# First full version of the fused attention, LayerNorm and FFN block kernel: five hand-synchronised engine programs with a software-pipelined block loop and split-fp16 FFN matmuls

A Trainium2 kernel in raw Bass, reviewed for correctness before it was run.

## The reference

~~~python
import numpy as np
import jax
import jax.numpy as jnp
def _softmax(x, axis=-1):
    return jax.nn.softmax(x, axis=axis)
def _gelu(x):
    return jax.nn.gelu(x, approximate=True)
def _silu(x):
    return jax.nn.silu(x)
def _sigmoid(x):
    return jax.nn.sigmoid(x)
def _layernorm(x, axis=-1, eps=1e-5):
    m = jnp.mean(x, axis=axis, keepdims=True)
    v = jnp.var(x, axis=axis, keepdims=True)
    return (x - m) / jnp.sqrt(v + eps)
def _scatter_add(tgt, idx, src, axis=0):
    return tgt.at[idx].add(src)
def _segment_sum(src, seg, n):
    return jax.ops.segment_sum(src, seg, n)
kernel_name = 'mk_conv_seq_d1_conv_nhwc512_2b4920'
def setup_inputs(seed: int = 0):
    np.random.seed(seed)
    _w = jnp.asarray
    def _rec_inputs():
        import jax
        import jax.numpy as jnp
        _gk = jax.random.key(seed)
        x = -0.0002928 + 1 * jax.random.normal(jax.random.fold_in(_gk, 1), (512, 4, 4, 512), jnp.float32)
        return x
    x = _rec_inputs()
    def _L0_conv_setup():
        import jax, jax.numpy as jnp
        import numpy as np
        import math
        NH = 8
        EPS = 1e-05
        def _pe(S, D):
            pos = jnp.arange(S, dtype=jnp.float32)[:, None]
            div = jnp.exp(jnp.arange(0, D, 2, dtype=jnp.float32) * (-math.log(10000.0) / D))
            ang = pos * div
            pe = jnp.zeros((S, D), jnp.float32)
            pe = pe.at[:, 0::2].set(jnp.sin(ang)).at[:, 1::2].set(jnp.cos(ang))
            return pe
        def _ln(x, g, b):
            m = x.mean(-1, keepdims=True)
            v = ((x - m) ** 2).mean(-1, keepdims=True)
            return (x - m) / jnp.sqrt(v + EPS) * g + b
        key = jax.random.key(seed)
        ks = jax.random.split(key, 6)
        S, H, W, D, dff = (512, 4, 4, 512, 2048)
        x = jax.random.normal(ks[0], (S, H, W, D), jnp.float32)
        s = 1.0 / math.sqrt(D)
        Wq = jax.random.normal(ks[1], (D, D), jnp.float32) * s
        Wfc = jax.random.normal(ks[2], (D, D), jnp.float32) * s
        W1 = jax.random.normal(ks[3], (dff, D), jnp.float32) * s
        b1 = jnp.zeros((dff,), jnp.float32)
        W2 = jax.random.normal(ks[4], (D, dff), jnp.float32) * (1.0 / math.sqrt(dff))
        b2 = jnp.zeros((D,), jnp.float32)
        g1 = jnp.ones((D,), jnp.float32)
        be1 = jnp.zeros((D,), jnp.float32)
        g2 = jnp.ones((D,), jnp.float32)
        be2 = jnp.zeros((D,), jnp.float32)
        return dict(x=x, Wq=Wq, Wfc=Wfc, W1=W1, b1=b1, W2=W2, b2=b2, g1=g1, be1=be1, g2=g2, be2=be2)
    _L0_conv_all = _L0_conv_setup()
    _L0_conv_in = {k: v for k, v in _L0_conv_all.items() if k in ('Wq', 'Wfc', 'W1', 'b1', 'W2', 'b2', 'g1', 'be1', 'g2', 'be2', )}
    del _L0_conv_all
    return {
        "x": x,
        "L0_conv_Wq": _L0_conv_in["Wq"],
        "L0_conv_Wfc": _L0_conv_in["Wfc"],
        "L0_conv_W1": _L0_conv_in["W1"],
        "L0_conv_b1": _L0_conv_in["b1"],
        "L0_conv_W2": _L0_conv_in["W2"],
        "L0_conv_b2": _L0_conv_in["b2"],
        "L0_conv_g1": _L0_conv_in["g1"],
        "L0_conv_be1": _L0_conv_in["be1"],
        "L0_conv_g2": _L0_conv_in["g2"],
        "L0_conv_be2": _L0_conv_in["be2"],
    }
def reference(x, L0_conv_Wq, L0_conv_Wfc, L0_conv_W1, L0_conv_b1, L0_conv_W2, L0_conv_b2, L0_conv_g1, L0_conv_be1, L0_conv_g2, L0_conv_be2):
    import jax
    import jax.numpy as jnp
    def _L0_conv_ref(x, Wq, Wfc, W1, b1, W2, b2, g1, be1, g2, be2):
        import jax, jax.numpy as jnp
        import numpy as np
        import math
        NH = 8
        EPS = 1e-05
        def _pe(S, D):
            pos = jnp.arange(S, dtype=jnp.float32)[:, None]
            div = jnp.exp(jnp.arange(0, D, 2, dtype=jnp.float32) * (-math.log(10000.0) / D))
            ang = pos * div
            pe = jnp.zeros((S, D), jnp.float32)
            pe = pe.at[:, 0::2].set(jnp.sin(ang)).at[:, 1::2].set(jnp.cos(ang))
            return pe
        def _ln(x, g, b):
            m = x.mean(-1, keepdims=True)
            v = ((x - m) ** 2).mean(-1, keepdims=True)
            return (x - m) / jnp.sqrt(v + EPS) * g + b
        S, H, Wd, D = x.shape
        depth = D // NH
        q = x @ Wq.T + _pe(S, D)[:, None, None, :]
        q5 = jnp.swapaxes(q.reshape(H, Wd, S, NH, depth), 2, 3)
        k_t = jnp.swapaxes(q5, 3, 4)
        scale = 1.0 / math.sqrt(depth)
        bmm_qk = jnp.einsum('hwink,hwijm->hwinm', q5 * scale, k_t)
        qk = jax.nn.softmax(bmm_qk, axis=-1)
        qk = jnp.einsum('hwink,hwijm->hwinm', qk, k_t)
        attn_weights = jax.nn.softmax(qk, axis=-1)
        out = jnp.einsum('hwijk,hwikn->hwijn', attn_weights, q5)
        attn_out = out.reshape(S, H, Wd, NH * depth) @ Wfc.T
        o1 = _ln(x + attn_out, g1, be1)
        ffn = jax.nn.relu(o1 @ W1.T + b1) @ W2.T + b2
        return _ln(o1 + ffn, g2, be2)
    def _gn(v, G=32, eps=1e-5):
        B_, H_, W_, C_ = v.shape
        g = v.reshape(B_, H_, W_, G, C_ // G)
        m = jnp.mean(g, axis=(1, 2, 4), keepdims=True)
        s = jnp.var(g, axis=(1, 2, 4), keepdims=True)
        return ((g - m) / jnp.sqrt(s + eps)).reshape(v.shape)
    def _ln_c(v, eps=1e-6):
        m = jnp.mean(v, axis=-1, keepdims=True)
        s = jnp.var(v, axis=-1, keepdims=True)
        return (v - m) / jnp.sqrt(s + eps)
    def _ln_t(v, eps=1e-5):
        m = jnp.mean(v, axis=-1, keepdims=True)
        s = jnp.var(v, axis=-1, keepdims=True)
        return (v - m) / jnp.sqrt(s + eps)
    def _to_tokens(v):
        B_, H_, W_, C_ = v.shape
        return v.reshape(B_, H_ * W_, C_)
    def _from_tokens(t, like):
        return t.reshape(like.shape)
    x = _L0_conv_ref(x, L0_conv_Wq, L0_conv_Wfc, L0_conv_W1, L0_conv_b1, L0_conv_W2, L0_conv_b2, L0_conv_g1, L0_conv_be1, L0_conv_g2, L0_conv_be2)
    return x
_drawn_inputs = setup_inputs
def setup_inputs(seed=0):
    import zlib
    import numpy as np
    out = dict(_drawn_inputs(seed))
    spreads = {'L0_conv_b1': (0.0, 0.1),
     'L0_conv_b2': (0.0, 0.1),
     'L0_conv_g1': (1.0, 0.2),
     'L0_conv_be1': (0.0, 0.1),
     'L0_conv_g2': (1.0, 0.2),
     'L0_conv_be2': (0.0, 0.1)}
    factors = {}
    for name, (base, spread) in spreads.items():
        noise = np.random.default_rng([zlib.crc32(name.encode()), seed]).standard_normal(out[name].shape)
        drawn = base * np.exp(spread * noise) if base else spread * noise
        out[name] = jnp.asarray(drawn.astype(out[name].dtype))
    for name, factor in factors.items():
        out[name] = (out[name] * factor).astype(out[name].dtype)
    return out
~~~

## The kernel

A first version; none has passed the check yet.

The kernel runs the whole layer over 16 blocks of 512 tokens. It uses the fact that the reference's einsums reduce attention to one softmax over per-token head sums, so each block and head yields a single output vector shared by 64 tokens. The FFN weights, its input and its hidden values are scaled by powers of two and split into fp16 high and low halves, with three products standing in for an fp32 matmul. While the FFN of block b runs, the attention and first LayerNorm of block b+1 are interleaved into its sixteen hidden steps, with explicit semaphores ordering the engines.

~~~python
import concourse.bass as bass
from concourse import mybir
from contextlib import ExitStack
D = 512
DFF = 2048
NH = 8
DEPTH = D // NH
TB = 512
NB = 16
P = 128
NT = TB // P
NC = D // P
NJ = DFF // P
SPB = TB // 16
EPS = 1e-5
def conv_seq_kernel(nc, x, wq, wqT, wfcT, w1T, b1, w2T, b2, g1, be1, g2, be2, pe, pe_r, masks, out):
    f32 = mybir.dt.float32
    f16 = mybir.dt.float16
    u32 = mybir.dt.uint32
    ALU = mybir.AluOpType
    ACT = mybir.ActivationFunctionType
    AX = mybir.AxisListType
    x_v = x.rearrange("(b p t) f -> b p (t f)", p=P, t=NT)
    out_v = out.rearrange("(b p t) f -> b p (t f)", p=P, t=NT)
    pe_v = pe.rearrange("(b s) f -> b s f", s=SPB)
    w1_v = w1T.rearrange("(c p) (q n) -> q p c n", p=P, q=4)
    w2_v = w2T.rearrange("(q j p) n -> q p j n", p=P, q=4)
    ctx = ExitStack()
    with ctx:
        def sb(name, shape, dt=f32):
            return ctx.enter_context(nc.sbuf_tensor(name, shape, dt))
        def pb(name):
            return ctx.enter_context(nc.psum_tensor(name, [P, 512], f32))
        def sem(name):
            return ctx.enter_context(nc.semaphore(name))
        w1hi = sb("w1hi", [P, NC, DFF], f16)
        w1lo = sb("w1lo", [P, NC, DFF], f16)
        w2 = sb("w2", [P, 2, NJ, D], f16)
        w2hi, w2lo = w2[:, 0], w2[:, 1]
        wqT_sb = sb("wqT_sb", [P, NC, D])
        wrB = sb("wrB", [P, NH, D])
        wfcS = sb("wfcS", [P, D])
        g1B = sb("g1B", [P, D])
        addB = sb("addB", [P, D])
        g2B = sb("g2B", [P, D])
        be2B = sb("be2B", [P, D])
        masks_sb = sb("masks_sb", [P, 3 * P + SPB])
        ident = masks_sb[:, 0:P]
        fold = masks_sb[:, P:2 * P]
        ones = masks_sb[:, 2 * P:3 * P]
        ind = masks_sb[:, 3 * P:3 * P + SPB]
        peR = sb("peR", [P, NB, NH])
        cols = sb("cols", [P, NJ + 2 * NC])
        colsS = sb("colsS", [P, NJ + 2 * NC])
        b1S = colsS[:, 0:NJ]
        g1S = colsS[:, NJ:NJ + NC]
        be1S = colsS[:, NJ + NC:NJ + 2 * NC]
        xb = sb("xb", [P, 2, NT, D])
        peb = sb("peb", [SPB, 2, D])
        yz = sb("yz", [P, NT, D])
        o1b = sb("o1b", [P, 2, NT, D])
        y2 = sb("y2", [P, NT, D])
        o1f = sb("o1f", [P, 2, TB])
        o1hi = sb("o1hi", [P, 2, NC, TB], f16)
        o1lo = sb("o1lo", [P, 2, NC, TB], f16)
        hf = sb("hf", [P, 2, TB])
        hhi = sb("hhi", [P, 2, TB], f16)
        hlo = sb("hlo", [P, 2, TB], f16)
        scr = sb("scr", [P, D])
        rr = sb("rr", [P, NT, NH])
        rp = sb("rp", [P, NT, NH])
        rs = sb("rs", [P, NT, NH])
        ee = sb("ee", [P, 2, NT, NH])
        es = sb("es", [P, 2, NH])
        rmx = sb("rmx", [P, NH])
        mxB = sb("mxB", [P, NH])
        xbT = sb("xbT", [P, NC, NH])
        zT = sb("zT", [SPB, NH])
        rden = sb("rden", [P, NH])
        ocx = sb("ocx", [P, NH, 16])
        bn = sb("bn", [P, 2, NT, 6])
        mv = sb("mv", [P, 2, NT, 2])
        var_eps = sb("var_eps", [P, 2, NT])
        rstd = sb("rstd", [P, 2, NT])
        nmr = sb("nmr", [P, 2, NT])
        half = sb("half", [P, NT])
        wmx = sb("wmx", [P, 16])
        amx = sb("amx", [P, 4])
        amxB = sb("amxB", [P, 4])
        bnd = sb("bnd", [P, 8])
        pw = sb("pw", [P, 4])
        sc = sb("sc", [P, 4])
        isc = sb("isc", [P, 4])
        cc = sb("cc", [P, 4])
        c1 = cc[:, 1:2]
        c2 = cc[:, 2:3]
        w1_st = w2[:, :, :, :].rearrange("p a j n -> p (a j n)").bitcast(f32).rearrange(
            "p (q c n) -> p q c n", q=4, c=NC)
        wq_st = y2
        wfc_st = o1b[:, 1]
        w2_st = [y2[:, :, :], o1b[:, 1]]
        be1_st = o1f[:, 0, :]
        b2_st = o1f[:, 1, :]
        acc = [pb(f"acc{t}") for t in range(NT)]
        hps = [pb(f"hps{t}") for t in range(2)]
        aux = [pb(f"aux{t}") for t in range(2)]
        dma_x = [sem("dma_x0"), sem("dma_x1")]
        dma_small, dma_wq, dma_wqT, dma_wfc = sem("dma_small"), sem("dma_wq"), sem("dma_wqT"), sem("dma_wfc")
        dma_w1 = [sem(f"dma_w1_{q}") for q in range(4)]
        dma_w2 = [sem(f"dma_w2_{q}") for q in range(2)]
        dma_out = sem("dma_out")
        wr_ready, wrB_ready, wfc_ready, wfcS_ready = sem("wr_ready"), sem("wrB_ready"), sem("wfc_ready"), sem("wfcS_ready")
        consts_set = sem("consts_set")
        w1_max, w2_max, small_max, max_all, max2_all = sem("w1_max"), sem("w2_max"), sem("small_max"), sem("max_all"), sem("max2_all")
        bound_ready, scale_step, scales_ready = sem("bound_ready"), sem("scale_step"), sem("scales_ready")
        w2_scale = sem("w2_scale")
        w1hi_ready, w1lo_ready, w2hi_ready, w2lo_ready = sem("w1hi_ready"), sem("w1lo_ready"), sem("w2hi_ready"), sem("w2lo_ready")
        addB_ready = sem("addB_ready")
        ffn1_done, ffn2_done = sem("ffn1_done"), sem("ffn2_done")
        hhi_ready, hf_ready, hlo_ready = sem("hhi_ready"), sem("hf_ready"), sem("hlo_ready")
        r_ready, rp_ready, rmx_ready, mx_ready, rs_ready = sem("r_ready"), sem("rp_ready"), sem("rmx_ready"), sem("mx_ready"), sem("rs_ready")
        e_ready, es_ready = sem("e_ready"), sem("es_ready")
        xbar_done, xbar_copied, o_done, ocx_ready, ao_done = sem("xbar_done"), sem("xbar_copied"), sem("o_done"), sem("ocx_ready"), sem("ao_done")
        y_ready, bn_ready, mv_ready, z_ready, zT_done = sem("y_ready"), sem("bn_ready"), sem("mv_ready"), sem("z_ready"), sem("zT_done")
        var_ready, rstd_ready = sem("var_ready"), sem("rstd_ready")
        o1hi_ready, o1f_ready, o1lo_ready = sem("o1hi_ready"), sem("o1f_ready"), sem("o1lo_ready")
        o1g_ready, o1b_ready = sem("o1g_ready"), sem("o1b_ready")
        y2_ready, bn2_ready, mv2_ready = sem("y2_ready"), sem("bn2_ready"), sem("mv2_ready")
        ln2_step, z2_ready, z2g_ready, out_ready = sem("ln2_step"), sem("z2_ready"), sem("z2g_ready"), sem("out_ready")
        block = ctx.enter_context(nc.Block())
        @block.sync
        def _(sp):
            def load_x(b, slot):
                sp.dma_start(xb[:, slot].rearrange("p t f -> p (t f)"), x_v[b]).then_inc(dma_x[slot], 16)
                sp.dma_start(peb[:, slot, :], pe_v[b]).then_inc(dma_x[slot], 16)
            sp.dma_start(wq_st[:, :, :], wq.rearrange("(c p) n -> p c n", p=P)).then_inc(dma_wq, 16)
            load_x(0, 0)
            for q in range(4):
                sp.dma_start(w1_st[:, q], w1_v[q]).then_inc(dma_w1[q], 16)
            load_x(1, 1)
            sp.wait_ge(wr_ready, NH)
            sp.wait_ge(wfc_ready, 1)
            for n in range(8):
                if 2 <= n < 6:
                    sp.wait_ge(w2_max, n - 1)
                if n >= 6:
                    sp.wait_ge(w2_max, 4)
                    sp.wait_ge(w2hi_ready, n - 5)
                    sp.wait_ge(w2lo_ready, n - 5)
                sp.dma_start(w2_st[n % 2], w2_v[n % 4]).then_inc(dma_w2[n % 2], 16)
            def block_io(b, slot, more):
                if more:
                    sp.wait_ge(y_ready, NT * (b + 1))
                    load_x(b + 2, slot)
                sp.wait_ge(out_ready, NT * (b + 1))
                sp.dma_start(out_v[b], y2[:, :, :].rearrange("p t f -> p (t f)")).then_inc(dma_out, 16)
            with nc.sync.Fori(0, NB // 2 - 1) as i:
                for par in range(2):
                    block_io(2 * i + par, par, True)
            for par in range(2):
                block_io(NB - 2 + par, par, False)
            sp.wait_ge(dma_out, 16 * NB)
        @block.gpsimd
        def _(pool):
            RMAX = bass.bass_isa.ReduceOp.max
            pool.memset(half[:, :], -0.5).then_inc(consts_set, 1)
            pool.memset(ocx[:, :, :], 0.0).then_inc(consts_set, 1)
            def token_max(n):
                pool.wait_ge(rmx_ready, n + 1)
                if not isinstance(n, int) or n > 0:
                    pool.wait_ge(rs_ready, n)
                pool.partition_all_reduce(mxB[:, :], rmx[:, :], P, RMAX).then_inc(mx_ready, 1)
            def inv_std(k, mv_sem, n):
                pool.wait_ge(mv_sem, NT * (n + 1))
                pool.tensor_scalar(var_eps[:, k], mv[:, k, :, 1], EPS, None, ALU.add).then_inc(var_ready, 1)
            def ln1(n, slot):
                inv_std(0, mv_ready, n)
                pool.wait_ge(var_ready, ln_count(n, 0) + 1)
                pool.tensor_tensor(rstd[:, 0], var_eps[:, 0], half[:, :], ALU.pow).then_inc(rstd_ready, 1)
                for t in range(NT):
                    pool.wait_ge(z_ready, NT * n + t + 1)
                    if t == 0 and (not isinstance(n, int) or n >= 2):
                        pool.wait_ge(y2_ready, NT * n)
                    if t == 0 and isinstance(n, int) and n == 0:
                        pool.wait_ge(addB_ready, 1)
                    pool.tensor_tensor(o1b[:, slot, t], yz[:, t], g1B[:, :], ALU.mult).then_inc(o1g_ready, 1)
                    pool.wait_ge(o1g_ready, NT * n + t + 1)
                    pool.tensor_tensor(o1b[:, slot, t], o1b[:, slot, t], addB[:, :], ALU.add).then_inc(o1b_ready, 1)
            def ln2(b):
                inv_std(1, mv2_ready, b)
                pool.wait_ge(var_ready, ln_count(b, 1) + 1)
                pool.tensor_tensor(rstd[:, 1], var_eps[:, 1], half[:, :], ALU.pow).then_inc(ln2_step, 1)
                pool.wait_ge(ln2_step, 3 * b + 1)
                pool.tensor_tensor(nmr[:, 1], mv[:, 1, :, 0], rstd[:, 1], ALU.mult).then_inc(ln2_step, 1)
                pool.wait_ge(ln2_step, 3 * b + 2)
                pool.tensor_scalar(nmr[:, 1], nmr[:, 1], -1.0, None, ALU.mult).then_inc(ln2_step, 1)
                pool.wait_ge(ln2_step, 3 * b + 3)
                for t in range(NT):
                    pool.tensor_scalar(y2[:, t], y2[:, t], rstd[:, 1, t:t + 1], nmr[:, 1, t:t + 1],
                                       ALU.mult, ALU.add).then_inc(z2_ready, 1)
                    pool.wait_ge(z2_ready, NT * b + t + 1)
                    pool.tensor_tensor(y2[:, t], y2[:, t], g2B[:, :], ALU.mult).then_inc(z2g_ready, 1)
                    pool.wait_ge(z2g_ready, NT * b + t + 1)
                    pool.tensor_tensor(y2[:, t], y2[:, t], be2B[:, :], ALU.add).then_inc(out_ready, 1)
            def ln_count(n, k):
                if k == 0:
                    return 2 * n - 1 if not isinstance(n, int) or n > 0 else 0
                return 2 * (n + 1) if not isinstance(n, int) or n < NB - 1 else 2 * n + 1
            pool.wait_ge(consts_set, 2)
            pool.wait_ge(w1_max, 5)
            pool.partition_all_reduce(amxB[:, 0:2], amx[:, 0:2], P, RMAX).then_inc(max_all, 1)
            token_max(0)
            ln1(0, 0)
            pool.wait_ge(w2_max, 5)
            pool.partition_all_reduce(amxB[:, 2:3], amx[:, 2:3], P, RMAX).then_inc(max2_all, 1)
            with nc.gpsimd.Fori(0, NB // 2 - 1) as i:
                for par in range(2):
                    token_max(2 * i + par + 1)
                    ln1(2 * i + par + 1, 1 - par)
                    ln2(2 * i + par)
            token_max(NB - 1)
            ln1(NB - 1, 1)
            ln2(NB - 2)
            ln2(NB - 1)
        @block.scalar
        def _(act):
            act.dma_start(masks_sb[:, :], masks).then_inc(dma_small, 16)
            act.dma_start(peR[:, :, :], pe_r.rearrange("p (b h) -> p b h", b=NB)).then_inc(dma_small, 16)
            for dst, src in ((g1B[:, :], g1), (be1_st, be1), (b2_st, b2), (g2B[:, :], g2), (be2B[:, :], be2)):
                act.dma_start(dst, src.unsqueeze(0).broadcast_to([P, D])).then_inc(dma_small, 16)
            with nc.allow_non_contiguous_dma(reason="small columns"):
                act.dma_start(cols[:, 0:NJ], b1.rearrange("(j p) -> p j", p=P)).then_inc(dma_small, 16)
                act.dma_start(cols[:, NJ:NJ + NC], g1.rearrange("(j p) -> p j", p=P)).then_inc(dma_small, 16)
                act.dma_start(cols[:, NJ + NC:NJ + 2 * NC], be1.rearrange("(j p) -> p j", p=P)).then_inc(dma_small, 16)
            act.dma_start(wqT_sb[:, :, :], wqT.rearrange("(c p) n -> p c n", p=P)).then_inc(dma_wqT, 16)
            act.dma_start(wfc_st, wfcT.rearrange("(c p) n -> p c n", p=P)).then_inc(dma_wfc, 16)
            banks = acc + hps + aux
            for h in range(NH):
                act.wait_ge(wr_ready, h + 1)
                act.activation(wrB[:, h], banks[h][:, :], ACT.Copy).then_inc(wrB_ready, 1)
            act.wait_ge(wfc_ready, 1)
            act.activation(wfcS[:, :], acc[0][:, :], ACT.Copy).then_inc(wfcS_ready, 1)
            def exp_scores(n, slot):
                act.wait_ge(rs_ready, n + 1)
                if not isinstance(n, int) or n >= 2:
                    act.wait_ge(xbar_done, n - 1)
                act.activation(ee[:, slot], rs[:, :, :], ACT.Exp).then_inc(e_ready, 1)
            def o1_chunk(n, slot, c):
                act.wait_ge(zT_done, NC * n + c + 1)
                act.activation(o1hi[:, slot, c], aux[c % 2][:, :], ACT.Identity,
                               bias=be1S[:, c:c + 1], scale=g1S[:, c:c + 1]).then_inc(o1hi_ready, 1)
                if c >= 2 or not isinstance(n, int) or n > 0:
                    act.wait_ge(o1lo_ready, NC * n + c - 1)
                act.activation(o1f[:, c % 2], aux[c % 2][:, :], ACT.Identity,
                               bias=be1S[:, c:c + 1], scale=g1S[:, c:c + 1]).then_inc(o1f_ready, 1)
            def hidden(g, j):
                s = j % 2
                act.wait_ge(ffn1_done, g + 1)
                if not isinstance(g, int) or g >= 2:
                    act.wait_ge(ffn2_done, g - 1)
                act.activation(hhi[:, s], hps[s][:, :], ACT.Relu,
                               bias=b1S[:, j:j + 1], scale=c1).then_inc(hhi_ready, 1)
                if not isinstance(g, int) or g >= 2:
                    act.wait_ge(hlo_ready, g - 1)
                act.activation(hf[:, s], hps[s][:, :], ACT.Relu,
                               bias=b1S[:, j:j + 1], scale=c1).then_inc(hf_ready, 1)
            exp_scores(0, 0)
            act.wait_ge(scales_ready, 1)
            for q in range(4):
                act.activation(w1hi[:, :, q * D:(q + 1) * D], w1_st[:, q], ACT.Copy,
                               scale=sc[:, 0:1]).then_inc(w1hi_ready, 1)
            for c in range(NC):
                o1_chunk(0, 0, c)
            hidden(0, 0)
            act.wait_ge(w2_scale, 1)
            act.wait_ge(w1lo_ready, 4)
            for q in range(4):
                act.wait_ge(dma_w2[q % 2], 16 * (3 + q // 2))
                act.activation(w2hi[:, 4 * q:4 * q + 4], w2_st[q % 2], ACT.Copy,
                               scale=sc[:, 3:4]).then_inc(w2hi_ready, 1)
            def block_steps(b, slot, front):
                for j in range(NJ):
                    if front or j < NJ - 1:
                        hidden(NJ * b + j + 1, (j + 1) % NJ)
                    if front and j == 6:
                        exp_scores(b + 1, 1 - slot)
                    if front and j in (13, 14):
                        for c in (0, 1) if j == 13 else (2, 3):
                            o1_chunk(b + 1, 1 - slot, c)
            with nc.scalar.Fori(0, NB // 2 - 1) as i:
                for par in range(2):
                    block_steps(2 * i + par, par, True)
            block_steps(NB - 2, 0, True)
            block_steps(NB - 1, 1, False)
        @block.vector
        def _(dve):
            def scores(n, slot, lo, hi):
                if lo == 0:
                    dve.wait_ge(dma_x[slot], 32 * (n // 2 + 1) if isinstance(n, int) else 16 * (n + (2 - slot)))
                for i in range(lo, hi):
                    t, h = i // NH, i % NH
                    dve.scalar_tensor_tensor(scr[:, :], xb[:, slot, t], 1.0, wrB[:, h], ALU.mult, ALU.mult,
                                             accum_out=rr[:, t, h:h + 1]).then_inc(r_ready, 1)
            def scores_max(n):
                dve.wait_ge(r_ready, NT * NH * (n + 1))
                dve.tensor_tensor(rp[:, :, :], rr[:, :, :], peR[:, n, :].unsqueeze(1).broadcast_to([P, NT, NH]),
                                  ALU.add).then_inc(rp_ready, 1)
                dve.wait_ge(rp_ready, n + 1)
                dve.tensor_reduce(rmx[:, :], rp[:, :, :].rearrange("p t h -> p h t"), AX.X,
                                  ALU.max).then_inc(rmx_ready, 1)
            def scores_shift(n):
                dve.wait_ge(mx_ready, n + 1)
                if not isinstance(n, int) or n > 0:
                    dve.wait_ge(e_ready, n)
                dve.tensor_tensor(rs[:, :, :], rp[:, :, :], mxB[:, :].unsqueeze(1).broadcast_to([P, NT, NH]),
                                  ALU.subtract).then_inc(rs_ready, 1)
            def exp_sum(n, slot):
                dve.wait_ge(e_ready, n + 1)
                dve.tensor_reduce(es[:, slot], ee[:, slot].rearrange("p t h -> p h t"), AX.X,
                                  ALU.add).then_inc(es_ready, 1)
            def xbar_out(n):
                dve.wait_ge(xbar_done, n + 1)
                if not isinstance(n, int) or n > 0:
                    dve.wait_ge(o_done, n)
                dve.tensor_copy(xbT[:, :, :], aux[0][:, 0:NC * NH].rearrange("p (c h) -> p c h", c=NC)).then_inc(xbar_copied, 1)
                dve.tensor_copy(zT[:, :], aux[0][0:SPB, 32:40]).then_inc(xbar_copied, 1)
                dve.reciprocal(rden[:, :], aux[0][:, 40:48]).then_inc(xbar_copied, 1)
            def head_rows(n):
                dve.wait_ge(o_done, n + 1)
                dve.wait_ge(xbar_copied, 3 * (n + 1))
                if isinstance(n, int) and n == 0:
                    dve.wait_ge(consts_set, 2)
                else:
                    dve.wait_ge(ao_done, n)
                for odd in range(2):
                    rows = slice(64 * odd, 64 * odd + 64)
                    heads = slice(odd, NH, 2)
                    src = aux[1][rows, odd:odd + 31:10].unsqueeze(2).broadcast_to([64, 4, 16])
                    dve.tensor_tensor(ocx[rows, heads, :], src,
                                      rden[rows, heads].unsqueeze(2).broadcast_to([64, 4, 16]),
                                      ALU.mult).then_inc(ocx_ready, 1)
            def add_attention(n, slot):
                dve.wait_ge(ao_done, n + 1)
                if not isinstance(n, int) or n > 0:
                    dve.wait_ge(zT_done, NC * n)
                    dve.wait_ge(o1b_ready, NT * n)
                for t in range(NT):
                    dve.tensor_tensor(yz[:, t], xb[:, slot, t], aux[0][:, :], ALU.add).then_inc(y_ready, 1)
            def stats(n, k, src, src_sem, bn_sem, mv_sem):
                for t in range(NT):
                    dve.wait_ge(src_sem, NT * (n + k) + t + 1)
                    dve.bn_stats(bn[:, k, t], src[:, t]).then_inc(bn_sem, 1)
                for t in range(NT):
                    dve.wait_ge(bn_sem, NT * n + t + 1)
                    dve.bn_aggr(mv[:, k, t], bn[:, k, t]).then_inc(mv_sem, 1)
            def normalise(n):
                dve.wait_ge(rstd_ready, n + 1)
                for t in range(NT):
                    dve.tensor_scalar(yz[:, t], yz[:, t], mv[:, 0, t, 0:1], rstd[:, 0, t:t + 1],
                                      ALU.subtract, ALU.mult).then_inc(z_ready, 1)
            def o1_low(n, slot, c):
                dve.wait_ge(o1f_ready, NC * n + c + 1)
                dve.wait_ge(o1hi_ready, NC * n + c + 1)
                dve.tensor_tensor(o1lo[:, slot, c], o1f[:, c % 2], o1hi[:, slot, c],
                                  ALU.subtract).then_inc(o1lo_ready, 1)
            def hidden_low(g, s):
                dve.wait_ge(hf_ready, g + 1)
                dve.wait_ge(hhi_ready, g + 1)
                if not isinstance(g, int) or g >= 2:
                    dve.wait_ge(ffn2_done, g - 1)
                dve.tensor_tensor(hlo[:, s], hf[:, s], hhi[:, s], ALU.subtract).then_inc(hlo_ready, 1)
            def add_ffn(b, slot):
                dve.wait_ge(ffn2_done, NJ * (b + 1))
                dve.wait_ge(o1b_ready, NT * (b + 1))
                if not isinstance(b, int) or b > 0:
                    dve.wait_ge(dma_out, 16 * b)
                for t in range(NT):
                    dve.scalar_tensor_tensor(y2[:, t], acc[t][:, :], c2, o1b[:, slot, t],
                                             ALU.mult, ALU.add).then_inc(y2_ready, 1)
            def power_of_two(cols_, first):
                step = [first]
                def then(ins):
                    step[0] += 1
                    ins.then_inc(scale_step, 1)
                    dve.wait_ge(scale_step, step[0])
                then(dve.tensor_scalar(bnd[:, cols_], bnd[:, cols_], 1e-30, None, ALU.max))
                then(dve.tensor_scalar(pw[:, cols_].bitcast(u32), bnd[:, cols_].bitcast(u32), 0x7F800000, None,
                                       ALU.bitwise_and))
                then(dve.tensor_scalar(sc[:, cols_].bitcast(u32), pw[:, cols_].bitcast(u32), 0x7F800000, None,
                                       ALU.bitwise_xor))
                then(dve.tensor_scalar(sc[:, cols_], sc[:, cols_], 2.0 ** 12, None, ALU.mult))
                then(dve.tensor_scalar(isc[:, cols_], pw[:, cols_], 2.0 ** -13, None, ALU.mult))
                return then
            dve.wait_ge(dma_small, 16 * 10)
            dve.tensor_tensor(addB[:, :], be1_st, b2_st, ALU.add).then_inc(addB_ready, 1)
            dve.tensor_reduce(amx[:, 1:2], cols[:, 0:NJ], AX.X, ALU.max, apply_absolute_value=True).then_inc(small_max, 1)
            dve.tensor_reduce(bnd[:, 4:5], g1B[:, :], AX.X, ALU.max, apply_absolute_value=True).then_inc(small_max, 1)
            dve.tensor_reduce(bnd[:, 5:6], be1_st, AX.X, ALU.max, apply_absolute_value=True).then_inc(small_max, 1)
            dve.wait_ge(wrB_ready, NH)
            scores(0, 0, 0, NT * NH)
            scores_max(0)
            for q in range(4):
                dve.wait_ge(dma_w1[q], 16)
                dve.tensor_reduce(wmx[:, q:q + 1], w1_st[:, q], AX.XY, ALU.max,
                                  apply_absolute_value=True).then_inc(w1_max, 1)
            dve.wait_ge(w1_max, 4)
            dve.wait_ge(small_max, 3)
            dve.tensor_reduce(amx[:, 0:1], wmx[:, 0:4], AX.X, ALU.max).then_inc(w1_max, 1)
            scores_shift(0)
            exp_sum(0, 0)
            xbar_out(0)
            head_rows(0)
            dve.wait_ge(max_all, 1)
            dve.tensor_copy(bnd[:, 0:1], amxB[:, 0:1]).then_inc(bound_ready, 1)
            dve.scalar_tensor_tensor(bnd[:, 1:2], bnd[:, 4:5], 23.0, bnd[:, 5:6], ALU.mult, ALU.add).then_inc(bound_ready, 1)
            dve.wait_ge(bound_ready, 2)
            dve.scalar_tensor_tensor(bnd[:, 6:7], bnd[:, 1:2], float(D), amxB[:, 0:1], ALU.mult, ALU.mult).then_inc(bound_ready, 1)
            dve.wait_ge(bound_ready, 3)
            dve.tensor_tensor(bnd[:, 2:3], bnd[:, 6:7], amxB[:, 1:2], ALU.add).then_inc(bound_ready, 1)
            dve.wait_ge(bound_ready, 4)
            then = power_of_two(slice(0, 3), 0)
            then(dve.tensor_tensor(cc[:, 0:1], isc[:, 0:1], isc[:, 1:2], ALU.mult))
            then(dve.tensor_tensor(c1, cc[:, 0:1], sc[:, 2:3], ALU.mult))
            then(dve.tensor_scalar(b1S, cols[:, 0:NJ], sc[:, 2:3], None, ALU.mult))
            then(dve.tensor_scalar(colsS[:, NJ:], cols[:, NJ:], sc[:, 1:2], None, ALU.mult))
            dve.tensor_copy(cc[:, 3:4], sc[:, 0:1]).then_inc(scales_ready, 1)
            add_attention(0, 0)
            stats(0, 0, yz, y_ready, bn_ready, mv_ready)
            for q in range(4):
                dve.wait_ge(w1hi_ready, q + 1)
                dve.scalar_tensor_tensor(w1lo[:, :, q * D:(q + 1) * D], w1_st[:, q], sc[:, 0:1],
                                         w1hi[:, :, q * D:(q + 1) * D], ALU.mult, ALU.subtract).then_inc(w1lo_ready, 1)
                if q == 0:
                    normalise(0)
            for c in range(NC):
                o1_low(0, 0, c)
            hidden_low(0, 0)
            for q in range(4):
                dve.wait_ge(dma_w2[q % 2], 16 * (1 + q // 2))
                dve.tensor_reduce(wmx[:, 8 + q:9 + q], w2_st[q % 2], AX.XY, ALU.max,
                                  apply_absolute_value=True).then_inc(w2_max, 1)
            dve.wait_ge(w2_max, 4)
            dve.tensor_reduce(amx[:, 2:3], wmx[:, 8:12], AX.X, ALU.max).then_inc(w2_max, 1)
            dve.wait_ge(max2_all, 1)
            dve.tensor_copy(bnd[:, 3:4], amxB[:, 2:3]).then_inc(bound_ready, 1)
            dve.wait_ge(bound_ready, 5)
            then = power_of_two(slice(3, 4), 9)
            then(dve.tensor_tensor(c2, isc[:, 2:3], isc[:, 3:4], ALU.mult))
            dve.tensor_copy(cc[:, 3:4], sc[:, 3:4]).then_inc(w2_scale, 1)
            for q in range(4):
                dve.wait_ge(w2hi_ready, q + 1)
                dve.scalar_tensor_tensor(w2lo[:, 4 * q:4 * q + 4], w2_st[q % 2], sc[:, 3:4],
                                         w2hi[:, 4 * q:4 * q + 4], ALU.mult, ALU.subtract).then_inc(w2lo_ready, 1)
            dve.memset(nmr[:, 0], 0.0).then_inc(y2_ready, NT)
            R_AT = [0, 4, 11, 18, 25, 32]
            def block_steps(b, slot, front):
                n, nslot = b + 1, 1 - slot
                for j in range(NJ):
                    if front and j == 8:
                        xbar_out(n)
                    if front and j == 9:
                        head_rows(n)
                    if front or j < NJ - 1:
                        hidden_low(NJ * b + j + 1, (j + 1) % 2)
                    if not front:
                        continue
                    if j < 5:
                        scores(n, nslot, R_AT[j], R_AT[j + 1])
                    if j == 4:
                        scores_max(n)
                    if j == 5:
                        scores_shift(n)
                    if j == 6:
                        exp_sum(n, nslot)
                    if j == 10:
                        add_attention(n, nslot)
                    if j == 11:
                        stats(n, 0, yz, y_ready, bn_ready, mv_ready)
                    if j == 12:
                        normalise(n)
                    if j in (13, 14):
                        for c in (0, 1) if j == 13 else (2, 3):
                            o1_low(n, nslot, c)
                add_ffn(b, slot)
                stats(b, 1, y2, y2_ready, bn2_ready, mv2_ready)
            with nc.vector.Fori(0, NB // 2 - 1) as i:
                for par in range(2):
                    block_steps(2 * i + par, par, True)
            block_steps(NB - 2, 0, True)
            block_steps(NB - 1, 1, False)
        @block.tensor
        def _(te):
            banks = acc + hps + aux
            te.wait_ge(dma_small, 16 * 10)
            te.wait_ge(dma_wq, 16)
            for h in range(NH):
                rows = slice(64 * (h % 2), 64 * (h % 2) + 64)
                te.matmul(banks[h][:, :], ones[rows, :], wq_st[rows, h // 2, :],
                          start=True, stop=True).then_inc(wr_ready, 1)
            te.wait_ge(dma_wfc, 16)
            te.wait_ge(wrB_ready, NH)
            for c in range(NC):
                mm = te.matmul(acc[0][:, :], fold, wfc_st[:, c], start=(c == 0), stop=(c == NC - 1))
            mm.then_inc(wfc_ready, 1)
            def weighted_x(n, slot):
                te.wait_ge(es_ready, n + 1)
                if not isinstance(n, int) or n > 0:
                    te.wait_ge(o1f_ready, NC * n - 1)
                for c in range(NC):
                    for t in range(NT):
                        te.matmul(aux[0][:, c * NH:(c + 1) * NH], xb[:, slot, t, c * P:(c + 1) * P],
                                  ee[:, slot, t], start=(t == 0), stop=(t == NT - 1))
                te.matmul(aux[0][0:SPB, 32:40], ind, es[:, slot], start=True, stop=True)
                te.matmul(aux[0][:, 40:48], ones, es[:, slot], start=True, stop=True).then_inc(xbar_done, 1)
            def project_q(n, slot):
                te.wait_ge(xbar_copied, 3 * (n + 1))
                if not isinstance(n, int) or n > 0:
                    te.wait_ge(o1f_ready, NC * n)
                for m in range(NC):
                    for c in range(NC):
                        te.matmul(aux[1][:, m * NH:(m + 1) * NH], wqT_sb[:, c, m * P:(m + 1) * P], xbT[:, c],
                                  start=(c == 0), stop=False)
                    mm = te.matmul(aux[1][:, m * NH:(m + 1) * NH], peb[:, slot, m * P:(m + 1) * P], zT[:, :],
                                   start=False, stop=True)
                mm.then_inc(o_done, 1)
            def project_out(n):
                te.wait_ge(ocx_ready, 2 * (n + 1))
                te.wait_ge(xbar_copied, 3 * (n + 1))
                te.matmul(aux[0][:, :], ocx[:, :, :].rearrange("p h r -> p (h r)"), wfcS[:, :],
                          start=True, stop=True).then_inc(ao_done, 1)
            def transpose_z(n, c):
                te.wait_ge(z_ready, NT * (n + 1))
                if c >= 2:
                    te.wait_ge(o1f_ready, NC * n + c - 1)
                for t in range(NT):
                    mm = te.transpose(aux[c % 2][:, t * P:(t + 1) * P], yz[:, t, c * P:(c + 1) * P], ident)
                mm.then_inc(zT_done, 1)
            def ffn1(g, j, slot):
                s = j % 2
                if not isinstance(g, int) or g >= 2:
                    te.wait_ge(hf_ready, g - 1)
                k = 0
                for c in range(NC):
                    cols_ = slice(j * P, (j + 1) * P)
                    for w, o in ((w1hi, o1hi), (w1hi, o1lo), (w1lo, o1hi)):
                        mm = te.matmul(hps[s][:, :], w[:, c, cols_], o[:, slot, c],
                                       start=(k == 0), stop=(k == 3 * NC - 1))
                        k += 1
                mm.then_inc(ffn1_done, 1)
            def ffn2(g, j, b):
                s = j % 2
                te.wait_ge(hhi_ready, g + 1)
                for t in range(NT):
                    if j == 0 and (not isinstance(b, int) or b > 0):
                        te.wait_ge(y2_ready, NT * b + t + 1)
                    tok = slice(t * P, (t + 1) * P)
                    te.matmul(acc[t][:, :], hhi[:, s, tok], w2hi[:, j], start=(j == 0), stop=False)
                    te.matmul(acc[t][:, :], hhi[:, s, tok], w2lo[:, j], start=False, stop=False)
                te.wait_ge(hlo_ready, g + 1)
                for t in range(NT):
                    tok = slice(t * P, (t + 1) * P)
                    mm = te.matmul(acc[t][:, :], hlo[:, s, tok], w2hi[:, j], start=False, stop=(j == NJ - 1))
                mm.then_inc(ffn2_done, 1)
            te.wait_ge(dma_x[0], 32)
            weighted_x(0, 0)
            te.wait_ge(dma_wqT, 16)
            project_q(0, 0)
            te.wait_ge(wfcS_ready, 1)
            project_out(0)
            for c in range(NC):
                transpose_z(0, c)
            te.wait_ge(w1lo_ready, 4)
            te.wait_ge(o1hi_ready, NC)
            te.wait_ge(o1lo_ready, NC)
            ffn1(0, 0, 0)
            te.wait_ge(w2lo_ready, 4)
            def block_steps(b, slot, front):
                n, nslot = b + 1, 1 - slot
                for j in range(NJ):
                    if front:
                        if j == 8:
                            weighted_x(n, nslot)
                        if j == 9:
                            project_q(n, nslot)
                        if j == 10:
                            project_out(n)
                        if j in (13, 14):
                            for c in (0, 1) if j == 13 else (2, 3):
                                transpose_z(n, c)
                        if j == NJ - 1:
                            te.wait_ge(o1hi_ready, NC * (n + 1))
                            te.wait_ge(o1lo_ready, NC * (n + 1))
                            ffn1(NJ * n, 0, nslot)
                    if j < NJ - 1:
                        ffn1(NJ * b + j + 1, j + 1, slot)
                    ffn2(NJ * b + j, j, b)
            with nc.tensor.Fori(0, NB // 2 - 1) as i:
                for par in range(2):
                    block_steps(2 * i + par, par, True)
            block_steps(NB - 2, 0, True)
            block_steps(NB - 1, 1, False)
def kernel(x, L0_conv_Wq, L0_conv_Wfc, L0_conv_W1, L0_conv_b1, L0_conv_W2, L0_conv_b2,
           L0_conv_g1, L0_conv_be1, L0_conv_g2, L0_conv_be2):
    import numpy as np
    import concourse.bacc as bacc
    from concourse.bass_utils import run_bass_kernel_spmd
    S = x.shape[0]
    pos = np.arange(S, dtype=np.float32)[:, None]
    div = np.exp(np.arange(0, D, 2, dtype=np.float32) * np.float32(-np.log(10000.0) / D)).astype(np.float32)
    ang = (pos * div).astype(np.float32)
    pe = np.zeros((S, D), np.float32)
    pe[:, 0::2] = np.sin(ang)
    pe[:, 1::2] = np.cos(ang)
    pr = pe.reshape(NB, SPB, NH, DEPTH).sum(-1, dtype=np.float64).astype(np.float32)
    p = np.arange(P)
    pe_r = np.ascontiguousarray(pr[:, p // 4, :].transpose(1, 0, 2).reshape(P, NB * NH))
    masks = np.concatenate([np.eye(P), (p[:, None] % 64 == p[None, :] % 64), np.ones((P, P)),
                            (p[:, None] // 4 == np.arange(SPB)[None, :])], axis=1).astype(np.float32)
    arrays = {
        "x": np.ascontiguousarray(x).reshape(-1, D),
        "wq": np.ascontiguousarray(L0_conv_Wq),
        "wqT": np.ascontiguousarray(np.asarray(L0_conv_Wq).T),
        "wfcT": np.ascontiguousarray(np.asarray(L0_conv_Wfc).T),
        "w1T": np.ascontiguousarray(np.asarray(L0_conv_W1).T),
        "b1": np.ascontiguousarray(L0_conv_b1),
        "w2T": np.ascontiguousarray(np.asarray(L0_conv_W2).T),
        "b2": np.ascontiguousarray(L0_conv_b2),
        "g1": np.ascontiguousarray(L0_conv_g1),
        "be1": np.ascontiguousarray(L0_conv_be1),
        "g2": np.ascontiguousarray(L0_conv_g2),
        "be2": np.ascontiguousarray(L0_conv_be2),
        "pe": pe,
        "pe_r": pe_r,
        "masks": masks,
    }
    nc = bacc.Bacc("TRN2", target_bir_lowering=False, num_devices=1)
    args = [nc.dram_tensor(f"in_{k}", a.shape, mybir.dt.float32, kind="ExternalInput").ap() for k, a in arrays.items()]
    out = nc.dram_tensor("out_y", (NB * TB, D), mybir.dt.float32, kind="ExternalOutput").ap()
    conv_seq_kernel(nc, *args, out)
    r = run_bass_kernel_spmd(nc, [{f"in_{k}": a for k, a in arrays.items()}], core_ids=[0])
    return r.results[0]["out_y"].reshape(x.shape)
~~~

## The check

The check is the build for the chip, then a run in the instruction-level simulator with its race detector on. The run must end, and the outputs must be finite and agree with the reference within bounds. The ways it can end:

A. it passes
B. a data race: two accesses to the same memory (SBUF, PSUM or DRAM) that nothing orders, a PSUM bank conflict among them
C. a semaphore race: a wait that different increments can meet, or an increment or clear that is not ordered with a wait and can change what the wait sees
D. deadlock or hang: instructions wait on each other for ever, whether the build finds the cycle, the simulator stops, or the run times out
E. NaN or inf turns up in an output or on the way
F. wrong values: finite, but they differ from the reference by more than the check allows
G. a read of memory that was never written or still holds another tile's data, or an access out of bounds
H. the build refuses the kernel: no space, an operand or instruction that the hardware rules do not allow, or a check of the builder such as low-precision accumulation
I. the chip stops the program with an error

## The review, before the run

**Algebra and layout.** In `hwink,hwijm->hwinm` both `k` and `j` are summed. The second softmax therefore sees only r[m], and the output does not depend on n. Token 4p+t of a block has head (4p+t)//64 = p//16, which matches `ocx` viewed as `p (h r)`. The slice `odd:odd+31:10` picks columns 10m+odd = 8m+(2m+odd), which are the right heads. `fold` sums Wfc over the eight 64-row groups, and `ind` uses p//4, the local s. Correct.

**Space.** SBUF comes to about 184 KiB per partition, under the roughly 208 KiB usable. PSUM uses 4+2+2 = 8 banks.

**Staging overlays.**
- `w1_st` lies in `w2`. ACT writes `w2hi` only after `act.wait_ge(w1lo_ready, 4)`, and DVE writes `w2lo` only after `w2hi_ready`.
- `y2` and `o1b[:, 1]` hold Wq and Wfc, then W2. Sync waits `wr_ready` 8 and `wfc_ready` 1, then `w2_max`, `w2hi_ready` and `w2lo_ready`. Only one transfer is in flight per `dma_w2` semaphore.
- Pool's first write to `o1b[:, 1]` is in ln1(1). It waits `y2_ready` >= 4, which the `nmr` memset supplies after the last `w2lo`.
- `be1_st` and `b2_st` in `o1f` are consumed by DVE long before `zT_done` lets ACT write there.

**Counts.**
- `y2_ready` starts at NT, so add_ffn(b) leaves NT*(b+2). PE's `NT * b + t + 1` and ln1's `NT * n` name the right block.
- `ln_count`: ln1(n) follows n + (n-1) = 2n-1 steps and ln2(b) follows 2b+2. The last ln2 follows 31, as coded.
- `dma_x` in the loop: n=2i+1 on slot 1 gives 32(i+1), and n=2i+2 on slot 0 gives 32(i+2). Both are right.
- `scale_step` reaches 9 before the second `power_of_two(slice(3, 4), 9)`.

**PSUM.**
- `hps[s]` is rewritten after `hf_ready` >= g-1, so ACT has read it twice.
- `aux[0]` is released by `o1f_ready` >= NC*n-1 before weighted_x, by `xbar_copied` before project_out, and by `z_ready` before the transposes.
- `aux[1]` is released by `o1f_ready` >= NC*n.
- `acc[t]` waits for `y2_ready` per t.
- Groups sharing an `aux` bank run one after another, so a later start clears only written bits, not finished data. The Trainium skill (PSUM — Partial Sum Buffer) states that rule.

**Buffer reuse.**
- `xb` and `peb` reload after `y_ready`, which follows add_attention.
- `ee` waits `xbar_done` >= n-1. `hhi` and `hlo` wait `ffn2_done` >= g-1, and `hf` waits `hlo_ready`.
- `yz` waits both `zT_done` and `o1b_ready`. `y2` waits `dma_out` >= 16b.
- `mxB` and `rmx` are ordered by `rs_ready` and `mx_ready`.
- Same-engine read-after-write has a wait or a transitive chain everywhere checked. Only `scr` has bare write-after-write, on in-order DVE, and nothing reads it.
- ACT writes one strided quarter of `w1hi` while DVE reads another. The bytes are disjoint.

**Deadlock.**
- At j=8..10, xbar_out and head_rows come before that step's hidden_low. PE issues weighted_x, project_q and project_out before its ffn1, so each wait points backwards.
- At j=15, PE issues ffn1 of the next block before the last ffn2, so hidden(16(b+1)) can finish before add_ffn.
- ln2(b-1) precedes token_max(b+1) on Pool and needs only the previous block's stats. No cycle found.

**Numerics.** XOR of the exponent field gives 2^(1-e); times 2^12, scaled values stay below 2^14, inside fp16. The hidden bound is about 512·42·0.22, so hidden scales by about 2, and low halves stay useful. The LayerNorm bound of 23 exceeds sqrt(511).

**Least trust.** What remains is whether builder and simulator accept particular forms:
- `accum_out` on `scalar_tensor_tensor`, which must sum.
- The integer immediate `0x7F800000` on u32 views. The Trainium skill (DVE: scalar operands, raw-bit mode, write accounting and state across instructions) says a bit-vector immediate is a raw pattern.
- `ALU.pow` as a Pool tensor_tensor.
- A compute increment of NT on the memset.
- `ACT.Copy` with a pointer scale, and register-indexed `peR[:, n, :]`.

The memset increment is the oddest, because the Trainium skill (Trainium Kernel Development and Optimization) gives 1 as the compute increment. None is clearly illegal.

A 0.63, B 0.08, C 0.03, D 0.04, E 0.01, F 0.06, G 0.02, H 0.12, I 0.01

Forecast: A

## The result

The version failed with a data race.

~~~text
RaceCondition: Single-core race (core 0)
WRITE(scr) without proper synchronization with prior op WRITE(scr) which is DVE instruction #5, but this WRITE is only synchronized with DVE instructions through #0.
Prior Instruction I-988 : DVE TensorScalarPtr wait:S[dma_x0]>=32 out=[dt.float32@scr_set:[[512, 128], [1, 512]], dt.float32@rr_set:[[32, 128], [1, 1]]] in=[dt.float32@xb_set:[[4096, 128], [1, 512]], 1, dt.float32@wrB_set:[[4096, 128], [1, 512]]] op0=AluOpType.mult reverse0=False op1=AluOpType.mult reverse1=False apply_transpose=False is_tensor_scalar_addr=False is_scalar_tensor_tensor=True is_tensor_tensor_scan=False negate_second_output=False  update:S[r_ready]++1
Current Instruction I-989 : DVE TensorScalarPtr out=[dt.float32@scr_set:[[512, 128], [1, 512]], dt.float32@rr_set+1:[[32, 128], [1, 1]]] in=[dt.float32@xb_set:[[4096, 128], [1, 512]], 1, dt.float32@wrB_set+512:[[4096, 128], [1, 512]]] op0=AluOpType.mult reverse0=False op1=AluOpType.mult reverse1=False apply_transpose=False is_tensor_scalar_addr=False is_scalar_tensor_tensor=True is_tensor_tensor_scan=False negate_second_output=False  update:S[r_ready]++1
~~~

## The repair

A later version passed the same check. Against the failing version:

~~~diff
--- before.py
+++ after.py
@@ -66,7 +66,7 @@
         hf = sb("hf", [P, 2, TB])
         hhi = sb("hhi", [P, 2, TB], f16)
         hlo = sb("hlo", [P, 2, TB], f16)
-        scr = sb("scr", [P, D])
+        scr = sb("scr", [P, 2, D])
         rr = sb("rr", [P, NT, NH])
         rp = sb("rp", [P, NT, NH])
         rs = sb("rs", [P, NT, NH])
@@ -165,12 +165,16 @@
             RMAX = bass.bass_isa.ReduceOp.max
             pool.memset(half[:, :], -0.5).then_inc(consts_set, 1)
             pool.memset(ocx[:, :, :], 0.0).then_inc(consts_set, 1)
+            def hold():
+                pool.wait_ge(consts_set, 2)
             def token_max(n):
+                hold()
                 pool.wait_ge(rmx_ready, n + 1)
                 if not isinstance(n, int) or n > 0:
                     pool.wait_ge(rs_ready, n)
                 pool.partition_all_reduce(mxB[:, :], rmx[:, :], P, RMAX).then_inc(mx_ready, 1)
             def inv_std(k, mv_sem, n):
+                hold()
                 pool.wait_ge(mv_sem, NT * (n + 1))
                 pool.tensor_scalar(var_eps[:, k], mv[:, k, :, 1], EPS, None, ALU.add).then_inc(var_ready, 1)
             def ln1(n, slot):
@@ -192,8 +196,10 @@
                 pool.tensor_tensor(rstd[:, 1], var_eps[:, 1], half[:, :], ALU.pow).then_inc(ln2_step, 1)
                 pool.wait_ge(ln2_step, 3 * b + 1)
                 pool.tensor_tensor(nmr[:, 1], mv[:, 1, :, 0], rstd[:, 1], ALU.mult).then_inc(ln2_step, 1)
+                hold()
                 pool.wait_ge(ln2_step, 3 * b + 2)
                 pool.tensor_scalar(nmr[:, 1], nmr[:, 1], -1.0, None, ALU.mult).then_inc(ln2_step, 1)
+                hold()
                 pool.wait_ge(ln2_step, 3 * b + 3)
                 for t in range(NT):
                     pool.tensor_scalar(y2[:, t], y2[:, t], rstd[:, 1, t:t + 1], nmr[:, 1, t:t + 1],
@@ -299,7 +305,9 @@
                     dve.wait_ge(dma_x[slot], 32 * (n // 2 + 1) if isinstance(n, int) else 16 * (n + (2 - slot)))
                 for i in range(lo, hi):
                     t, h = i // NH, i % NH
-                    dve.scalar_tensor_tensor(scr[:, :], xb[:, slot, t], 1.0, wrB[:, h], ALU.mult, ALU.mult,
+                    if i >= 2 or not isinstance(n, int) or n > 0:
+                        dve.wait_ge(r_ready, NT * NH * n + i - 1)
+                    dve.scalar_tensor_tensor(scr[:, i % 2], xb[:, slot, t], 1.0, wrB[:, h], ALU.mult, ALU.mult,
                                              accum_out=rr[:, t, h:h + 1]).then_inc(r_ready, 1)
             def scores_max(n):
                 dve.wait_ge(r_ready, NT * NH * (n + 1))
@@ -351,6 +359,7 @@
                     dve.wait_ge(src_sem, NT * (n + k) + t + 1)
                     dve.bn_stats(bn[:, k, t], src[:, t]).then_inc(bn_sem, 1)
                 for t in range(NT):
+                    dve.wait_ge(consts_set, 2)
                     dve.wait_ge(bn_sem, NT * n + t + 1)
                     dve.bn_aggr(mv[:, k, t], bn[:, k, t]).then_inc(mv_sem, 1)
             def normalise(n):
~~~

## Which parts matter

Each of these was run through the same check:

- the repair without its part at lines 174 to 174 (from `pool.wait_ge(mv_sem, NT * (n + 1))`) of the failing version: passed the check
- the repair without its part at lines 195 to 197 (from `pool.wait_ge(ln2_step, 3 * b + 2)`) of the failing version: passed the check
- the repair without its part at lines 354 to 354 (from `dve.wait_ge(bn_sem, NT * n + t + 1)`) of the failing version: passed the check
- only the part of the repair at lines 69 to 69 (from `scr = sb("scr", [P, D])`) of the failing version: was refused by the build ("AssertionError: scalar_tensor_tensor free size mismatch: AP[0] has 1024 elements per partition, AP[1] has 512 elements per partition /   line 639, in kernel: conv_seq_kernel(nc, *args, out) /   line 295, in conv_seq_kernel: @block.vector")
- only the part of the repair at lines 302 to 302 (from `dve.scalar_tensor_tensor(scr[:, :], xb[:, slot, t], 1.0, wrB[:, h], AL`) of the failing version: was refused by the build ("AssertionError: scalar_tensor_tensor free size mismatch: AP[0] has 1 elements per partition, AP[1] has 512 elements per partition /   line 641, in kernel: conv_seq_kernel(nc, *args, out) /   line 295, in conv_seq_kernel: @block.vector")
- the repair without its part at lines 69 to 69 (from `scr = sb("scr", [P, D])`) of the failing version: was refused by the build ("AssertionError: scalar_tensor_tensor free size mismatch: AP[0] has 1 elements per partition, AP[1] has 512 elements per partition /   line 648, in kernel: conv_seq_kernel(nc, *args, out) /   line 301, in conv_seq_kernel: @block.vector")

## Why

**The fault.** `scores` issues up to 32 Vector instructions in a row. Each one dumps its elementwise product into the same tile:

`dve.scalar_tensor_tensor(scr[:, :], xb[:, slot, t], 1.0, wrB[:, h], ALU.mult, ALU.mult,`

Of the two outputs, only the `accum_out` column of `rr` changes its place with each pass. `scr` is `sb("scr", [P, D])`, one buffer, and there is no wait inside the loop. Within one call, every instruction after the first overwrites bytes that its predecessor wrote, and nothing tells the checker that the predecessor has finished.

**How the message arises.** Four Vector instructions precede `scores(0, 0, 0, NT * NH)`: the `addB` add and the three `tensor_reduce` of `small_max`. The first score instruction is therefore the fifth, and the message calls it DVE instruction #5. Its operands, `rr_set` and `wrB_set` without offset, are those of i = 0 (t = 0, h = 0). The current instruction has `rr_set+1` and `wrB_set+512`, which is i = 1 (t = 0, h = 1).

Up to here Vector has waited only on `dma_small`, `wrB_ready` and `dma_x`. DMAs and ScalarE raise these, and none of them follows from a Vector instruction. So Vector is known to be synchronised with itself only "through #0". Both instructions write `scr`, and the first such pair in the program is reported. Each instruction does increment `r_ready`, but the first wait on it is in `scores_max`, after all 32 instructions of the block.

**What removes it.** Two parts act together. `scr` becomes `[P, 2, D]`, with instruction i writing `scr[:, i % 2]`. Before it comes `dve.wait_ge(r_ready, NT * NH * n + i - 1)`.

Instruction i−2 of block n supplies increment number 32n + i − 1, so the wait covers exactly the earlier writer of the same half. For n > 0, i = 0 waits for 32n − 1, which is i = 30 of the previous block, in the same half. For n = 0 the first two instructions use fresh halves and need no wait. This is a real completion order, so it is a cure, and one earlier score instruction may still be in flight.

The runs tie the two parts together. Either one alone, or the repair without the declaration, is refused by the build over free sizes. No run shows the wait with a single buffer. Keeping `scr` as `[P, D]` and waiting for `NT * NH * n + i` should also order the writes (not run).

**What has nothing to do with it.** The `hold()` call in `inv_std`, the two in `ln2` (as a pair), and the extra `consts_set` wait before `bn_aggr` were each left out in turn, and each version passed. The code agrees: `consts_set` stops at 2. Pool waits for 2 before its first `token_max`, and Vector waits for it in `head_rows(0)`, before the first `stats`. The `hold()` in `token_max` is redundant by the same reasoning, but its removal was not run.

**Not settled.** No run has the two `scr` parts alone, with all the `consts_set` waits dropped together. The purpose of those waits is not shown.

## On a chip

Probably only the checker objects: in the code `scr` appears solely as this discarded output, each `accum_out` goes to its own column of `rr`, and `scores_max` waits on `r_ready` before reading `rr`. This rests on the code; the Trainium skill (VectorE: DVE Perf Modes) measures stale same-engine reads after writes, but nothing shown measures two unordered writes, and no chip run was made.

## The review in hindsight

The review found the exact place and then dismissed it: "Only `scr` has bare write-after-write, on in-order DVE, and nothing reads it." It took in-order issue on one engine as ordering, and took dead data as exempt. Neither was checked against what the race detector asks of two Vector writes to the same bytes, which is whether a wait or an explicit drain separates them.

The kernel itself pointed the other way. `scores_max` waits on `rp_ready`, which the preceding Vector instruction raises, and the `then` helper of `power_of_two` waits on `scale_step` after every step. Same-engine order is bought with semaphores there, and the `scr` loop has increments but no wait. Listing the waits ahead of `scores(0, 0, 0, NT * NH)` would have shown that Vector had waited on nothing of its own.

The "Least trust" list left `scr` out, and the review gave B 0.08. The forms it doubted instead, such as `accum_out`, the `0x7F800000` immediates, `ALU.pow` on Pool and the memset's increment of NT, all stay unchanged in the version that passed.

## What to carry to other kernels

In hand-synchronised code, check write-after-write on scratch outputs as strictly as read-after-write: a discarded elementwise result beside an `accum_out` is still a write to the checker. Issue order on one engine did not count as ordering here; a wait on the earlier writer's own increment did. When rotating a scratch over k halves, verify that the wait before instruction i covers instruction i−k, across the seam between calls too. The Trainium skill (VectorE: DVE Perf Modes) likewise warns that the drain between Vector instructions is not a data-visibility fence.
